# A change to a kernel

A Trainium2 kernel in Tile. Each change is traced through the code before it is run; then its result is given, and at the end why.

## The inputs

From the reference program:

~~~python
kernel_name = 'mk_conv_preact_d2_conv_nhwc384_e00607'
def setup_inputs(seed: int = 0):
    np.random.seed(seed)
    _w = jnp.asarray
    def _rec_inputs():
        import jax
        import jax.numpy as jnp
        _gk = jax.random.key(seed)
        x = -0.000357 + 1 * jax.random.normal(jax.random.fold_in(_gk, 1), (16, 56, 56, 384), jnp.float32)
        return x
    x = _rec_inputs()
    def _L0_conv_setup():
        import math
        import jax, jax.numpy as jnp
        import numpy as np
        WINDOW = 7
        N_HEAD = 12
        DIM_HEAD = 32
        DIM = 384
        SHIFT = True
        BATCH, H, W = (16, 56, 56)
        def _create_mask(ws, d, upper_lower, left_right):
            m = np.zeros((ws * ws, ws * ws), dtype=np.float32)
            if upper_lower:
                m[-d * ws:, :-d * ws] = 1
                m[:-d * ws, -d * ws:] = 1
            if left_right:
                m = m.reshape(ws, ws, ws, ws)
                m[:, -d:, :, :-d] = float('-inf')
                m[:, :-d, :, -d:] = float('-inf')
                m = m.reshape(ws * ws, ws * ws)
            return m
        _D = WINDOW // 2
        UL_MASK = jnp.asarray(_create_mask(WINDOW, _D, True, False) > 0)
        LR_MASK = jnp.asarray(_create_mask(WINDOW, _D, False, True) > 0)
        def _pos_index():
            idx = np.stack(np.meshgrid(np.arange(WINDOW), np.arange(WINDOW), indexing='ij'), -1).reshape(-1, 2)
            dist = idx[None, :, :] - idx[:, None, :] + (WINDOW - 1)
            return jnp.asarray(dist[..., 0] * (2 * WINDOW - 1) + dist[..., 1])
        POS = _pos_index()
        key = jax.random.key(seed)
        k1, k2, k3, k4, k5 = jax.random.split(key, 5)
        scale = 1.0 / math.sqrt(DIM)
        return {'x': jax.random.normal(k1, (BATCH, H, W, DIM), dtype=jnp.float32), 'w_qkv': jax.random.normal(k2, (3 * N_HEAD * DIM_HEAD, DIM), dtype=jnp.float32) * scale, 'w_out': jax.random.normal(k3, (DIM, N_HEAD * DIM_HEAD), dtype=jnp.float32) * scale, 'b_out': jax.random.normal(k4, (DIM,), dtype=jnp.float32) * 0.01, 'rel_pos_table': jax.random.normal(k5, ((2 * WINDOW - 1) ** 2, N_HEAD), dtype=jnp.float32) * 0.02}
    _L0_conv_all = _L0_conv_setup()
    _L0_conv_in = {k: v for k, v in _L0_conv_all.items() if k in ('w_qkv', 'w_out', 'b_out', 'rel_pos_table', )}
    del _L0_conv_all
    def _L1_conv_setup():
        import jax, jax.numpy as jnp
        import numpy as np
        from jax import lax
        key = jax.random.key(seed)
        k1, k2 = jax.random.split(key)
        x = jax.random.normal(k1, (16, 112, 112, 384), dtype=jnp.float32)
        w = jax.random.normal(k2, (3, 3, 384, 1), dtype=jnp.float32)
        return {'x': x, 'w': w}
    _L1_conv_all = _L1_conv_setup()
    _L1_conv_in = {k: v for k, v in _L1_conv_all.items() if k in ('w', )}
    del _L1_conv_all
    return {
        "x": x,
        "L0_conv_w_qkv": _L0_conv_in["w_qkv"],
        "L0_conv_w_out": _L0_conv_in["w_out"],
        "L0_conv_b_out": _L0_conv_in["b_out"],
        "L0_conv_rel_pos_table": _L0_conv_in["rel_pos_table"],
        "L1_conv_w": _L1_conv_in["w"],
    }
~~~

## The kernel

This version passes the check below.

~~~python
import math
from contextlib import ExitStack
import concourse.bass as bass
import concourse.tile as tile
from concourse import mybir
from concourse.masks import make_identity
from concourse._compat import with_exitstack
F32 = mybir.dt.float32
AF = mybir.ActivationFunctionType
ALU = mybir.AluOpType
AX = mybir.AxisListType
WIN = 7
SHIFT = WIN // 2
GROUPS = 32
EPS = 1e-5
NEG = -1.0e30
def group_blocks(nch, gsize, P=128):
    n = nch // P
    return [
        (k, m)
        for m in range(n)
        for k in range(n)
        if (k * P) // gsize <= ((m + 1) * P - 1) // gsize and (m * P) // gsize <= ((k + 1) * P - 1) // gsize
    ]
@with_exitstack
def kernel_body(
    ctx: ExitStack,
    tc: tile.TileContext,
    x: bass.AP,
    w_qkv: bass.AP,
    w_out: bass.AP,
    b_out: bass.AP,
    rel_table: bass.AP,
    w_dw: bass.AP,
    gmat: bass.AP,
    wmask: bass.AP,
    out: bass.AP,
):
    nc = tc.nc
    P = 128
    B, H, W, C = x.shape
    NH = rel_table.shape[1]
    D = C // NH
    NC = C // P
    HPC = P // D
    T = WIN * WIN
    NS = H // WIN
    NW = W // WIN
    ST = WIN * W
    UW = 4
    UPS = NW // UW
    NU = NS * UPS
    HT = 64
    BR = 14
    NB = H // BR
    R = W + SHIFT
    LT = 2 * W
    NL = -(-ST // LT)
    QT = HT + T
    OT = 2 * W
    LG = 2
    QSCALE = 1.0 / math.sqrt(D)
    REL = 2 * WIN - 1
    GS = C // GROUPS
    const = ctx.enter_context(tc.tile_pool(name="const", bufs=1))
    dram = ctx.enter_context(tc.tile_pool(name="dram", bufs=3, space=bass.MemoryType.DRAM))
    xpool = ctx.enter_context(tc.tile_pool(name="x", bufs=12))
    io = ctx.enter_context(tc.tile_pool(name="io", bufs=3))
    two = ctx.enter_context(tc.tile_pool(name="two", bufs=2))
    vpool = ctx.enter_context(tc.tile_pool(name="v", bufs=5))
    ptpool = ctx.enter_context(tc.tile_pool(name="pt", bufs=4))
    bpool = ctx.enter_context(tc.tile_pool(name="xb", bufs=2))
    opool = ctx.enter_context(tc.tile_pool(name="o", bufs=5))
    ypool = ctx.enter_context(tc.tile_pool(name="y", bufs=2))
    small = ctx.enter_context(tc.tile_pool(name="small", bufs=2))
    ps_s = ctx.enter_context(tc.tile_pool(name="ps_s", bufs=1, space=bass.MemoryType.PSUM))
    ps = ctx.enter_context(tc.tile_pool(name="ps", bufs=4, space=bass.MemoryType.PSUM))
    def bank(name):
        return ps.tile([P, 512], F32, tag="mm", name=name)
    ident = const.tile([P, P], F32, tag="ident", name="ident")
    make_identity(nc, ident)
    bo_sb = const.tile([P, NC], F32, tag="bo", name="bo_sb")
    power = const.tile([P, 1], F32, tag="power", name="power")
    wq_t = const.tile([P, NC, 3 * C], F32, tag="wq", name="wq_t")
    wo_t = const.tile([P, NC, C], F32, tag="wo", name="wo_t")
    dw_t = const.tile([P, NC, 9], F32, tag="dw", name="dw_t")
    bias = const.tile([P, 2, NH, 2, T], F32, tag="bias", name="bias")
    xn = const.tile([P, NC, NW, HT], F32, tag="xn", name="xn")
    qk = const.tile([P, 2 * NC, ST + HT - T], F32, tag="qk", name="qk")
    vt = const.tile([P, NC, NW, HT], F32, tag="vt", name="vt")
    xls = [const.tile([P, NL, C], F32, tag=f"xl{n}", name=f"xl{n}") for n in range(2)]
    es = [const.tile([P, NH, 2, HT], F32, tag=f"e{n}", name=f"e{n}") for n in range(2)]
    hps = [const.tile([P, BR + 2, W + 2], F32, tag=f"hp{n}", name=f"hp{n}") for n in range(2)]
    spare = [
        *(e.rearrange("q h w k -> q (h w k)").rearrange("q (t c) -> q t c", c=C) for e in es),
        *(a.rearrange("p c w t -> p (c w t)").rearrange("p (t c) -> p t c", c=C) for a in (xn, vt)),
    ]
    def clear():
        for xl in xls:
            nc.gpsimd.memset(xl[:, NL - 1, :], 0.0)
        for t in spare:
            nc.gpsimd.memset(t[:, NL - 1, :], 0.0)
    def clear_more():
        nc.gpsimd.memset(power, -0.5)
        for t in (qk[:, :, ST:], *hps):
            nc.gpsimd.memset(t, 0.0)
    def clear_again():
        for t in spare:
            nc.vector.memset(t, 0.0)
    staged = []
    def fetch_weights():
        rows = [w[r * P : (r + 1) * P, :] for w in (w_qkv, w_out) for r in range(w.shape[0] // P)]
        for n in range(0, len(rows), NC):
            wl = xpool.tile([P, NC, ST], F32, tag="x", name=f"wl_{n}")
            for k in range(NC):
                nc.scalar.dma_start(wl[:, k, :C], rows[n + k])
            staged.append(wl)
    def load_weights(n):
        for k in range(NC):
            pw = bank(f"pw_{n}_{k}")
            for c in range(NC):
                nc.tensor.transpose(pw[:, c * P : (c + 1) * P], staged[n][:, k, c * P : (c + 1) * P], ident)
            dst, r = (wq_t, NC * n + k) if n < NC else (wo_t, k)
            copy = nc.scalar.copy if k == 1 else nc.vector.tensor_copy
            copy(dst[:, :, r * P : (r + 1) * P], pw[:, : NC * P].rearrange("p (c q) -> p c q", c=NC))
    def load_depthwise():
        wl = [io.tile([P, LG, C], F32, tag="io", name=f"dwl{n}")[:9, 0, :] for n in range(3)]
        nc.scalar.dma_start(wl[0], w_dw.rearrange("a b c o -> (a b) (c o)"))
        for c in range(NC):
            nc.scalar.dma_start(bo_sb[:, c : c + 1], b_out[c * P : (c + 1) * P].unsqueeze(1))
        nc.vector.tensor_scalar(wl[1], wl[0], -1.0, 1.0, ALU.max, ALU.min)
        nc.vector.tensor_scalar(wl[0], wl[1], 0.0, None, ALU.is_gt)
        nc.vector.tensor_scalar(wl[2], wl[1], 0.0, None, ALU.is_lt)
        nc.vector.tensor_tensor(wl[0], wl[0], wl[2], ALU.subtract)
        nc.vector.tensor_tensor(wl[0], wl[0], wl[1], ALU.subtract)
        nc.vector.tensor_tensor(wl[0], wl[0], wl[1], ALU.add)
        pw = bank("pdw")
        for c in range(NC):
            nc.tensor.transpose(pw[:, c * 9 : (c + 1) * 9], wl[0][:, c * P : (c + 1) * P], ident[:9, :9])
        nc.vector.tensor_copy(dw_t, pw[:, : NC * 9].rearrange("p (c t) -> p c t", c=NC))
    loaded_bias = []
    def load_bias(queue, first_q, last_q):
        if not loaded_bias:
            rel = ypool.tile([P, NC, WIN, R], F32, tag="y", name="rel").rearrange("q c h w -> q (c h w)")[:, : T * NH]
            nc.gpsimd.memset(rel, 0.0)
            loaded_bias.append(rel)
        rel = loaded_bias[0]
        flat = rel.rearrange("q (a n) -> q a n", a=WIN)
        for q in range(first_q, last_q):
            qr, qc = divmod(q, WIN)
            first = (WIN - 1 - qr) * REL + (WIN - 1 - qc)
            row = rel_table[first : first + 1, :]
            src = bass.AP(
                tensor=row.tensor,
                offset=row.offset,
                ap=[[NH, 1], [REL * NH, WIN], [1, WIN * NH]],
            )
            queue.dma_start(flat[q : q + 1], src)
        if last_q < T:
            return
        queue.dma_start(flat[HT : HT + T], flat[0:T])
        mask = ypool.tile([P, NC, WIN, R], F32, tag="y", name="mask").rearrange("q c h w -> q (c h w)")[:, : 2 * T]
        mask = mask.rearrange("q (v k) -> q v k", v=2)
        nc.gpsimd.memset(mask, 0.0)
        for w in range(2):
            queue.dma_start(mask[w * HT : w * HT + T], wmask[0:T, :, 0:T])
        loaded_bias.append(mask)
    def add_bias():
        rel, mask = loaded_bias
        rel_n = rel.rearrange("q (k j i) -> q i j k", j=NC, i=HPC)
        for v in range(2):
            for w in range(2):
                for i in range(HPC):
                    nc.vector.tensor_tensor(
                        bias[:, v, i * NC : (i + 1) * NC, w, :],
                        rel_n[:, i],
                        mask[:, v].unsqueeze(1).to_broadcast([P, NC, T]),
                        ALU.add,
                    )
    stats, coefs, parts = {}, {}, {}
    def norm_gather(key, queue):
        st = stats.pop(key)
        name = "%d_%d" % key
        mv = small.tile([P, NC, 2], F32, tag="mv", name=f"mv{name}")
        for c in range(NC):
            nc.vector.bn_aggr(mv[:, c, :], st[:, c].rearrange("p s k -> p (s k)"))
        if key[0]:
            nc.vector.tensor_tensor(mv[:, :, 0], mv[:, :, 0], bo_sb, ALU.add)
        by_channel = dram.tile([C, 2], F32, tag="mvd", name=f"mvd{name}")
        queue.dma_start(by_channel.rearrange("(c p) k -> p c k", p=P), mv)
        gt = small.tile([GROUPS, GS, 2], F32, tag="gt", name=f"gt{name}")
        queue.dma_start(gt.rearrange("g n k -> g (n k)"), by_channel.rearrange("(g n) k -> g (n k)", n=GS))
        parts[key] = gt
    def norm_scale(key, queue, pool=nc.gpsimd):
        gt = parts.pop(key)
        name = "%d_%d" % key
        g = small.tile([GROUPS, 4], F32, tag="g", name=f"g{name}")
        mean, var, rstd, shift = (g[:, n : n + 1] for n in range(4))
        dev = small.tile([GROUPS, GS], F32, tag="dev", name=f"dev{name}")
        def fold(x):
            n = GS
            while n > 1:
                half = n // 2
                pool.tensor_tensor(x[:, :half], x[:, :half], x[:, n - half : n], ALU.add)
                n -= half
        pool.tensor_copy(dev, gt[:, :, 0])
        fold(dev)
        pool.tensor_scalar(mean, dev[:, 0:1], 1.0 / GS, None, ALU.mult)
        pool.tensor_tensor(dev, gt[:, :, 0], mean.to_broadcast([GROUPS, GS]), ALU.subtract)
        pool.tensor_tensor(dev, dev, dev, ALU.mult)
        pool.tensor_tensor(dev, dev, gt[:, :, 1], ALU.add)
        fold(dev)
        pool.tensor_scalar(var, dev[:, 0:1], 1.0 / GS, EPS, ALU.mult, ALU.add)
        nc.gpsimd.tensor_tensor(rstd, var, power[:GROUPS], ALU.pow)
        pool.tensor_tensor(shift, mean, rstd, ALU.mult)
        pool.tensor_scalar(shift, shift, -1.0, None, ALU.mult)
        both = small.tile([GROUPS, GS, 2], F32, tag="both", name=f"both{name}")
        pool.tensor_copy(both, g[:, 2:4].unsqueeze(1).to_broadcast([GROUPS, GS, 2]))
        by_channel = dram.tile([C, 2], F32, tag="cod", name=f"cod{name}")
        queue.dma_start(by_channel.rearrange("(g n) k -> g (n k)", n=GS), both.rearrange("g n k -> g (n k)"))
        coef = small.tile([P, NC, 2], F32, tag="coef", name=f"coef{name}", bufs=4)
        queue.dma_start(coef, by_channel.rearrange("(c p) k -> p c k", p=P))
        coefs[key] = coef
    xs = {}
    def staging(s):
        if NS > s >= 2 and s < 2 + len(spare):
            return spare[s - 2]
        return xls[s % 2]
    def fetch(s):
        b, r = divmod(s, NS)
        xl = staging(s)
        first = r * WIN + SHIFT
        for odd in range(2):
            t, end = 0, (WIN + 1 - odd) // 2
            while t < end:
                row = (first + odd + 2 * t) % H
                n = min(end - t, (H - row + 1) // 2)
                rows = x[b, row : row + 2 * n - 1 : 2].rearrange("t w c -> w t c")
                here = xl[odd * W : (odd + 1) * W, t : t + n, :]
                for lo, hi in ((SHIFT, SHIFT + 48), (SHIFT + 48, W), (W, R)):
                    nc.sync.dma_start(here[lo - SHIFT : hi - SHIFT], rows[lo % W : (hi - 1) % W + 1])
                t += n
    def load(s, c):
        b, r = divmod(s, NS)
        if (0, b) not in stats:
            stats[0, b] = small.tile([P, NC, NS, 6], F32, tag="st0", name=f"st0_{b}", bufs=1)
        if c == 0:
            xs[s] = xpool.tile([P, NC, ST], F32, tag="x", name=f"x_{s}")
        pt = bank(f"pl_{s}_{c}")
        for t in range(NL):
            n = min(LT, max(ST - t * LT, HT + 1))
            nc.tensor.transpose(
                pt[:, t * LT : t * LT + n], staging(s)[:n, t, c * P : (c + 1) * P], ident[:n, :n]
            )
        nc.scalar.copy(
            xs[s][:, c, :].rearrange("p (w r c) -> p r w c", r=WIN, c=WIN),
            pt[:, :ST].rearrange("p (r w c) -> p r w c", w=NW, c=WIN),
        )
        nc.vector.bn_stats(stats[0, b][:, c, r, :], xs[s][:, c, :])
    vs, ots, pts, ys = {}, {}, {}, {}
    shifted = {}
    def normalize(s):
        coef = coefs[0, s // NS]
        for c in range(NC):
            nc.scalar.activation(
                xn[:, c, :, :T],
                xs[s][:, c, :].rearrange("p (w t) -> p w t", t=T),
                AF.Identity,
                bias=coef[:, c, 1:2],
                scale=coef[:, c, 0:1],
            )
    def query_key(s, m):
        pq = bank(f"pq_{s}_{m}")
        for c in range(NC):
            nc.tensor.matmul(
                pq[:, :ST].rearrange("p (w t) -> p w t", t=T),
                wq_t[:, c, m * P : (m + 1) * P],
                xn[:, c, :, :T],
                start=(c == 0),
                stop=(c == NC - 1),
            )
        nc.scalar.copy(qk[:, m, :ST], pq[:, :ST])
    def value(s, m):
        pv = bank(f"pv_{s}_{m}")
        for c in range(NC):
            nc.tensor.matmul(
                pv[:, :ST].rearrange("p (w t) -> p w t", t=T),
                wq_t[:, c, 2 * C + m * P : 2 * C + (m + 1) * P],
                xn[:, c, :, :T],
                start=(c == 0),
                stop=(c == NC - 1),
            )
        nc.scalar.copy(vt[:, m, :, :T], pv[:, :ST].rearrange("p (w t) -> p w t", t=T))
    def by_key(s, n):
        pk = bank(f"pk_{s}_{n}")
        for m in range(NC):
            nc.tensor.transpose(
                pk[:, m * P : (m + 1) * P], vt[:, m, 2 * n : 2 * n + 2].rearrange("p w t -> p (w t)"), ident
            )
        v = vpool.tile([P, C], F32, tag="v", name=f"v_{s}_{n}")
        nc.scalar.copy(v, pk[:, :C])
        vs[UPS * s + n // 2, n % 2] = v
    def scores(u):
        s, n = divmod(u, UPS)
        pp = ps_s.tile([P, HPC, 512], F32, tag="s", name=f"ps_{u}")
        for j in range(NC):
            for w in range(2):
                for r in range(2):
                    for i in range(HPC):
                        part = slice(i * D, (i + 1) * D)
                        q0 = (n * UW + 2 * r + w) * T
                        k0 = (2 * j + w) * T
                        nc.tensor.matmul(
                            pp[r * HT : (r + 1) * HT, i, k0 : k0 + T],
                            qk[part, j, q0 : q0 + HT],
                            qk[part, NC + j, q0 : q0 + T],
                            start=True,
                            stop=True,
                        )
        t = two.tile([P, HPC * NC * 2 * T], F32, tag="t", name=f"t_{u}", bufs=1)
        nc.vector.scalar_tensor_tensor(
            t.rearrange("q (i n) -> q i n", i=HPC),
            pp[:, :, : NC * 2 * T],
            QSCALE,
            bias[:, int(s % NS == NS - 1)].rearrange("q (i j) w k -> q i (j w k)", i=HPC),
            ALU.mult,
            ALU.add,
        )
        tr = t.rearrange("q (n k) -> q n k", k=T)
        top = small.tile([P, 2 * NH], F32, tag="top", name=f"top_{u}")
        nc.vector.tensor_reduce(top, tr, AX.X, ALU.max)
        nc.vector.tensor_tensor(tr, tr, top.unsqueeze(2).to_broadcast([P, 2 * NH, T]), ALU.subtract)
        shifted[u] = tr
    def softmax(u):
        e = es[u % 2].rearrange("q h w k -> q (h w) k")[:, :, :T]
        nc.scalar.activation(e, shifted.pop(u), AF.Exp)
        total = small.tile([P, 2 * NH], F32, tag="total", name=f"total_{u}")
        nc.vector.tensor_reduce(total, e, AX.X, ALU.add)
        inv = small.tile([P, 2 * NH], F32, tag="inv", name=f"inv_{u}")
        nc.vector.reciprocal(inv, total)
        nc.vector.tensor_tensor(e, e, inv.unsqueeze(2).to_broadcast([P, 2 * NH, T]), ALU.mult)
    def transpose(u, j):
        pp = bank(f"pp_{u}_{j}")
        for i in range(HPC):
            nc.tensor.transpose(
                pp[:, i * P : i * P + QT],
                es[u % 2][:QT, i * NC + j].rearrange("q w k -> q (w k)"),
                ident[:QT, :QT],
            )
        pt = ptpool.tile([P, HPC * 2, T], F32, tag="pt", name=f"pt_{u}_{j}")
        nc.scalar.copy(pt, pp.rearrange("k (n q) -> k n q", q=HT)[:, :, :T])
        pts[u, j] = pt
    def attend(u):
        s, n = divmod(u, UPS)
        if n == 0:
            ots[s] = two.tile([P, NC, ST], F32, tag="ot", name=f"ot_{s}")
        po = [bank(f"po_{u}_{w}") for w in range(2)]
        for j in range(NC):
            pt = pts.pop((u, j))
            for r in range(2):
                for i in range(HPC):
                    for w in range(2):
                        h = HPC * j + i
                        keys = slice(w * HT, w * HT + T)
                        nc.tensor.matmul(
                            po[w][i * D : (i + 1) * D, (2 * j + r) * T : (2 * j + r + 1) * T],
                            vs[u, r][keys, h * D : (h + 1) * D],
                            pt[keys, 2 * i + r, :],
                            start=True,
                            stop=True,
                        )
        ot = ots[s][:, :, n * UW * T : (n + 1) * UW * T].rearrange("p j (r w q) -> p j r w q", r=2, w=2)
        for w in range(2):
            nc.scalar.copy(
                ot[:, :, :, w, :], po[w][:, : NC * 2 * T].rearrange("p (j r q) -> p j r q", j=NC, r=2)
            )
    def project(s, m):
        b, r = divmod(s, NS)
        if (1, b) not in stats:
            stats[1, b] = small.tile([P, NC, NS, 6], F32, tag="st1", name=f"st1_{b}", bufs=1)
        if m == 0:
            ys[s] = ypool.tile([P, NC, WIN, R], F32, tag="y", name=f"y_{s}")
        py = bank(f"py_{s}_{m}")
        for c in range(NC):
            nc.tensor.matmul(
                py[:, :ST],
                wo_t[:, c, m * P : (m + 1) * P],
                ots[s][:, c, :],
                start=(c == 0),
                stop=(c == NC - 1),
            )
        view = ys[s][:, m, :, SHIFT:R]
        nc.vector.tensor_tensor(
            view.rearrange("p r (w c) -> p w r c", c=WIN),
            py[:, :ST].rearrange("p (w r c) -> p w r c", r=WIN, c=WIN),
            xs[s][:, m, :].rearrange("p (w r c) -> p w r c", r=WIN, c=WIN),
            ALU.add,
        )
        nc.vector.bn_stats(stats[1, b][:, m, r, :], view)
        if m == NC - 1:
            if b not in mids:
                mids[b] = dram.tile([P, NC, H, R], F32, tag="mid", name=f"mid_{b}")
            del xs[s]
            yt = ys.pop(s)
            nc.gpsimd.tensor_copy(yt[:, :, :, 0:SHIFT], yt[:, :, :, W:R])
            r0 = r * WIN + SHIFT
            n = min(WIN, H - r0)
            nc.gpsimd.dma_start(mids[b][:, :, r0 : r0 + n, :], yt[:, :, 0:n, :])
            if n < WIN:
                nc.gpsimd.dma_start(mids[b][:, :, 0 : WIN - n, :], yt[:, :, n:WIN, :])
    mids, bands, outs, centers = {}, {}, {}, {}
    def center(b):
        coef = coefs[1, b]
        pool = nc.gpsimd
        cen = small.tile([P, NC, 2], F32, tag="cen", name=f"cen_{b}")
        pool.tensor_tensor(cen[:, :, 0], coef[:, :, 0], bo_sb, ALU.mult)
        pool.tensor_tensor(coef[:, :, 1], coef[:, :, 1], cen[:, :, 0], ALU.add)
        pool.tensor_tensor(cen, coef, dw_t[:, :, 4].unsqueeze(2).to_broadcast([P, NC, 2]), ALU.mult)
        pool.tensor_scalar(cen[:, :, 0], cen[:, :, 0], 1.0, None, ALU.add)
        pool.tensor_tensor(cen[:, :, 1], cen[:, :, 1], bo_sb, ALU.add)
        centers[b] = cen
    def band(b, k, c):
        lo, hi = max(k * BR - 1, 0), min((k + 1) * BR + 1, H)
        at = lo - (k * BR - 1)
        xb = bpool.tile([P, BR + 2, R], F32, tag="xb", name=f"xb_{b}_{k}_{c}")
        rows = xb[:, at : at + hi - lo, :]
        nc.sync.dma_start(rows, mids[b][:, c, lo:hi, :])
        bands[b, k, c] = (xb, rows, at, hi - lo)
    count, padded = [0], {}
    def pad(b, k, c):
        coef, cen = coefs[1, b], centers[b]
        xb, rows, at, n = bands.pop((b, k, c))
        hp = hps[count[0] % 2]
        count[0] += 1
        if k == 0:
            nc.gpsimd.memset(hp[:, 0, :], 0.0)
        if k == NB - 1:
            nc.gpsimd.memset(hp[:, BR + 1, :], 0.0)
        nc.scalar.activation(
            hp[:, at : at + n, 1 : W + 1],
            rows[:, :, 0:W],
            AF.Identity,
            bias=coef[:, c, 1:2],
            scale=coef[:, c, 0:1],
        )
        padded[b, k, c] = (hp, xb)
    def middle(b, k, c):
        hp, xb = padded[b, k, c]
        acc = opool.tile([P, BR, W], F32, tag="o", name=f"o_{b}_{k}_{c}")
        nc.scalar.activation(
            acc,
            xb[:, 1 : BR + 1, 0:W],
            AF.Identity,
            bias=centers[b][:, c, 1:2],
            scale=centers[b][:, c, 0:1],
        )
        outs[b, k, c] = acc
    def tap(b, k, c, t):
        dy, dx = divmod(t, 3)
        acc = outs[b, k, c]
        hp, _ = padded[b, k, c]
        nc.vector.scalar_tensor_tensor(
            acc, hp[:, dy : dy + BR, dx : dx + W], dw_t[:, c, t : t + 1], acc, ALU.mult, ALU.add
        )
    def store(b, k, g):
        todo = range(g * LG, min((g + 1) * LG, BR * W // OT))
        flat = [outs[b, k, c].rearrange("p h w -> p (h w)") for c in range(NC)]
        xo = io.tile([P, LG, C], F32, tag="io", name=f"xo_{b}_{k}_{g}")
        for n, t in enumerate(todo):
            po = bank(f"px_{b}_{k}_{t}")
            for c in range(NC):
                nc.tensor.transpose(po[:OT, c * P : (c + 1) * P], flat[c][:, t * OT : (t + 1) * OT], ident)
            nc.scalar.copy(xo[:OT, n, :], po[:OT, :C])
        n = len(todo)
        first = k * BR * W + g * LG * OT
        rows = out[b].rearrange("h w c -> (h w) c")[first : first + n * OT, :]
        nc.sync.dma_start(rows.rearrange("(t p) c -> p t c", p=OT), xo[:OT, :n])
    side = {}
    def at(when, f, *args):
        side.setdefault(int(when), []).append((when, f, args))
    def plan_conv(p, first, step, lead, late, queue):
        at(first, norm_gather, (1, p), queue)
        at(first + 0.1, norm_scale, (1, p), queue)
        at(first + 0.2, center, p)
        first += lead
        for n in range(NB * NC):
            k, c = divmod(n, NC)
            when = first + step * n
            at(when - 1.3 * step, band, p, k, c)
            at(when - 0.65 * step, pad, p, k, c)
            at(when - 0.45 * step, middle, p, k, c)
            for i, t in enumerate((0, 1, 2, 3, 5, 6, 7, 8)):
                at(when + step * i / 8, tap, p, k, c, t)
            if c == NC - 1:
                tiles = -(-BR * W // OT // LG)
                for g in range(tiles):
                    at(when + step + late + 0.3 * g, store, p, k, g)
    def plan_load(b):
        for r in range(NS):
            when = NU * (b - 1) + max(1.3 + 1.2 * r, 2 * r - 3.9)
            if r < 2:
                at(max(NU * (b - 1) - 3 + 1.5 * r, 0.1 * r), fetch, b * NS + r)
            for c in range(NC):
                at(when + 0.9 * c / NC, load, b * NS + r, c)
            if r + 2 < NS:
                at(when + 0.7, fetch, b * NS + r + 2)
        at(when + 0.8, norm_gather, (0, b), nc.gpsimd)
        at(when + 0.9, norm_scale, (0, b), nc.gpsimd)
    def heavy(u):
        s, half = divmod(u, UPS)
        if half == 0:
            todo = [[] for _ in range(2 * NC)]
            if s + 1 < B * NS:
                for m in range(2 * NC):
                    todo[m].append((query_key, (s + 1, m)))
            for n, m in enumerate((0, 1, 4, 5)):
                todo[m].append((by_key, (s, n)))
            if s > 0 and s % NS == 0:
                todo += [[(project, (s - 1, m))] for m in range(NC)]
        else:
            todo = [[] for _ in range(NC)]
            if s + 1 < B * NS:
                for m in range(NC):
                    todo[m].append((value, (s + 1, m)))
            if s > 0 and s % NS:
                todo += [[(project, (s - 1, m))] for m in range(NC)]
            else:
                todo.append([])
            if s + 2 < B * NS:
                todo[min(NC + 1, len(todo) - 1)].append((normalize, (s + 2,)))
        return todo
    def run(todo):
        for f, args in todo:
            f(*args)
    with tc.manual_schedule():
        clear()
        for s in range(2 + len(spare)):
            fetch(s)
        fetch_weights()
        clear_more()
        load_bias(nc.gpsimd, 0, 38)
        for s in range(NS):
            for c in range(NC):
                load(s, c)
            if s + 2 + len(spare) < NS:
                fetch(s + 2 + len(spare))
            if s % 2 and s > 1:
                load_weights(s // 2 - 1)
        norm_gather((0, 0), nc.sync)
        clear_again()
        norm_scale((0, 0), nc.sync, nc.vector)
        load_bias(nc.gpsimd, 38, T)
        load_weights(NC)
        load_depthwise()
        add_bias()
        normalize(0)
        run([(query_key, (0, m)) for m in range(2 * NC)])
        scores(0)
        run([(value, (0, m)) for m in range(NC)])
        normalize(1)
        softmax(0)
        for b in range(1, B):
            plan_load(b)
            plan_conv(b - 1, NU * b + 1, 1.3 if b < B - 1 else 1.1, 3, 0.6, nc.gpsimd)
        for u in range(B * NU):
            todo = heavy(u)
            light = [(w, f, a) for w, f, a in sorted(side.pop(u, []), key=lambda i: i[0])]
            if u + 1 < B * NU:
                scores(u + 1)
            slots = max(len(todo), NC + 1)
            for i in range(slots):
                if i < len(todo):
                    run(todo[i])
                if i == NC - 1 and u + 1 < B * NU:
                    softmax(u + 1)
                if i < NC:
                    transpose(u, i)
                elif i == NC:
                    attend(u)
                while light and light[0][0] - u <= (i + 1) / slots:
                    _, g, a = light.pop(0)
                    g(*a)
            for _, g, a in light:
                g(*a)
        run([(project, (B * NS - 1, m)) for m in range(NC)])
        plan_conv(B - 1, B * NU, 1.0, 1.3, 0.1, nc.sync)
        for _, g, a in sorted((i for u in side for i in side[u]), key=lambda i: i[0]):
            g(*a)
_INS = ["x", "L0_conv_w_qkv", "L0_conv_w_out", "L0_conv_b_out", "L0_conv_rel_pos_table", "L1_conv_w"]
def kernel(**inputs):
    import numpy as _np
    import concourse.bacc as _bacc
    import concourse.tile as _tile
    from concourse import mybir as _mybir
    from concourse.bass_utils import run_bass_kernel_spmd as _run
    nc = _bacc.Bacc("TRN2", target_bir_lowering=False, num_devices=1)
    given = {name: _np.ascontiguousarray(inputs[name]) for name in _INS}
    C = given["x"].shape[3]
    gs = C // GROUPS
    ch = _np.arange(128)
    given["gmat"] = _np.stack(
        [
            ((k * 128 + ch[:, None]) // gs == (m * 128 + ch[None, :]) // gs) / _np.float32(gs)
            for k, m in group_blocks(C, gs)
        ],
        axis=1,
    ).astype(_np.float32)
    win, tok = _np.divmod(_np.arange(2 * WIN * WIN), WIN * WIN)
    low = tok >= (WIN - SHIFT) * WIN
    other = win[:, None] != win[None, :]
    given["wmask"] = _np.where(
        _np.stack([other, other | (low[:, None] != low[None, :])], axis=1), _np.float32(NEG), _np.float32(0)
    )
    arrays, args = {}, []
    for name, a in given.items():
        arrays[f"in_{name}_dram"] = a
        args.append(nc.dram_tensor(f"in_{name}_dram", a.shape, _mybir.dt.from_np(a.dtype), kind="ExternalInput").ap())
    shape = given["x"].shape
    args.append(nc.dram_tensor("out_0_dram", shape, F32, kind="ExternalOutput").ap())
    with _tile.TileContext(nc) as tc:
        kernel_body(tc, *args)
    r = _run(nc, [arrays], core_ids=[0])
    return r.results[0]["out_0_dram"]
~~~

## The check

Each version is built for the chip and then run in the instruction-level simulator with its race detector on. The run must end, and the outputs must be finite and agree with the reference within bounds. A version can fail by a data race, a semaphore race, a deadlock, NaN or inf, wrong values, a read of memory that it has not written, or a refusal by the build. The simulator fills memory that was never written with NaN and refuses most reads of bytes that still belong to an earlier tile. Tile gives a tile its slot at its first write; tiles of one tag take their slots in the order in which the code first writes them, while other ready work may be reordered; a deadlock over slots is found when the kernel is built. The race detector takes semaphore waits and drains, with what follows from them, as order. Queue order serves between TensorE's matmuls and transposes, except in the row-tile case below; on another engine it does not order a compute instruction's write after an earlier compute instruction's read, whatever the distance. It also counts as data races, when nothing orders them, two engines on one PSUM bank and 32-partition quadrant, reads included; two matmuls from different row tiles of one tiling mode into one bank and quadrant; and two Pool instructions in which different Q7 cores both read or both write the same 16 partitions, the cores being counted from each operand's start partition. A wait on an engine's compute instruction covers its earlier compute instructions. Most reads of SBUF or PSUM bytes last written under another tensor's name are refused, padding included.

## Change 1, to the kernel above

~~~diff
--- before.py
+++ after.py
@@ -6,6 +6,7 @@
 from concourse.masks import make_identity
 from concourse._compat import with_exitstack
 F32 = mybir.dt.float32
+I32 = mybir.dt.int32
 AF = mybir.ActivationFunctionType
 ALU = mybir.AluOpType
 AX = mybir.AxisListType
@@ -62,13 +63,14 @@
     QSCALE = 1.0 / math.sqrt(D)
     REL = 2 * WIN - 1
     GS = C // GROUPS
+    LIMIT = 1600.0
     const = ctx.enter_context(tc.tile_pool(name="const", bufs=1))
     dram = ctx.enter_context(tc.tile_pool(name="dram", bufs=3, space=bass.MemoryType.DRAM))
-    xpool = ctx.enter_context(tc.tile_pool(name="x", bufs=12))
+    xpool = ctx.enter_context(tc.tile_pool(name="x", bufs=11))
     io = ctx.enter_context(tc.tile_pool(name="io", bufs=3))
     two = ctx.enter_context(tc.tile_pool(name="two", bufs=2))
     vpool = ctx.enter_context(tc.tile_pool(name="v", bufs=5))
-    ptpool = ctx.enter_context(tc.tile_pool(name="pt", bufs=4))
+    ptpool = ctx.enter_context(tc.tile_pool(name="pt", bufs=3))
     bpool = ctx.enter_context(tc.tile_pool(name="xb", bufs=2))
     opool = ctx.enter_context(tc.tile_pool(name="o", bufs=5))
     ypool = ctx.enter_context(tc.tile_pool(name="y", bufs=2))
@@ -81,6 +83,10 @@
     make_identity(nc, ident)
     bo_sb = const.tile([P, NC], F32, tag="bo", name="bo_sb")
     power = const.tile([P, 1], F32, tag="power", name="power")
+    ones = const.tile([P, P], F32, tag="ones", name="ones")
+    far = const.tile([P, NC, UW * T], F32, tag="far", name="far")
+    seen = const.tile([P, B], F32, tag="seen", name="seen")
+    again = const.tile([P, 1], I32, tag="again", name="again")
     wq_t = const.tile([P, NC, 3 * C], F32, tag="wq", name="wq_t")
     wo_t = const.tile([P, NC, C], F32, tag="wo", name="wo_t")
     dw_t = const.tile([P, NC, 9], F32, tag="dw", name="dw_t")
@@ -102,6 +108,9 @@
             nc.gpsimd.memset(t[:, NL - 1, :], 0.0)
     def clear_more():
         nc.gpsimd.memset(power, -0.5)
+        nc.gpsimd.memset(ones, 1.0)
+        nc.gpsimd.memset(far, 0.0)
+        nc.gpsimd.memset(seen, 0.0)
         for t in (qk[:, :, ST:], *hps):
             nc.gpsimd.memset(t, 0.0)
     def clear_again():
@@ -139,7 +148,7 @@
             nc.tensor.transpose(pw[:, c * 9 : (c + 1) * 9], wl[0][:, c * P : (c + 1) * P], ident[:9, :9])
         nc.vector.tensor_copy(dw_t, pw[:, : NC * 9].rearrange("p (c t) -> p c t", c=NC))
     loaded_bias = []
-    def load_bias(queue, first_q, last_q):
+    def load_bias(queue, first_q, last_q, fast):
         if not loaded_bias:
             rel = ypool.tile([P, NC, WIN, R], F32, tag="y", name="rel").rearrange("q c h w -> q (c h w)")[:, : T * NH]
             nc.gpsimd.memset(rel, 0.0)
@@ -148,7 +157,7 @@
         flat = rel.rearrange("q (a n) -> q a n", a=WIN)
         for q in range(first_q, last_q):
             qr, qc = divmod(q, WIN)
-            first = (WIN - 1 - qr) * REL + (WIN - 1 - qc)
+            first = qr * REL + qc if fast else (WIN - 1 - qr) * REL + (WIN - 1 - qc)
             row = rel_table[first : first + 1, :]
             src = bass.AP(
                 tensor=row.tensor,
@@ -165,9 +174,12 @@
         for w in range(2):
             queue.dma_start(mask[w * HT : w * HT + T], wmask[0:T, :, 0:T])
         loaded_bias.append(mask)
-    def add_bias():
+    def add_bias(fast):
         rel, mask = loaded_bias
         rel_n = rel.rearrange("q (k j i) -> q i j k", j=NC, i=HPC)
+        if fast:
+            rel_n = rel_n[:, :, :, ::-1]
+        loaded_bias.clear()
         for v in range(2):
             for w in range(2):
                 for i in range(HPC):
@@ -196,6 +208,8 @@
         name = "%d_%d" % key
         g = small.tile([GROUPS, 4], F32, tag="g", name=f"g{name}")
         mean, var, rstd, shift = (g[:, n : n + 1] for n in range(4))
+        if key[0]:
+            var = seen[:GROUPS, key[1] : key[1] + 1]
         dev = small.tile([GROUPS, GS], F32, tag="dev", name=f"dev{name}")
         def fold(x):
             n = GS
@@ -223,7 +237,7 @@
         coefs[key] = coef
     xs = {}
     def staging(s):
-        if NS > s >= 2 and s < 2 + len(spare):
+        if NS > s >= 2 and s < 2 + len(spare) and staged:
             return spare[s - 2]
         return xls[s % 2]
     def fetch(s):
@@ -258,7 +272,7 @@
         )
         nc.vector.bn_stats(stats[0, b][:, c, r, :], xs[s][:, c, :])
     vs, ots, pts, ys = {}, {}, {}, {}
-    shifted = {}
+    raw, shifted, sums, news = {}, {}, {}, []
     def normalize(s):
         coef = coefs[0, s // NS]
         for c in range(NC):
@@ -300,7 +314,7 @@
         v = vpool.tile([P, C], F32, tag="v", name=f"v_{s}_{n}")
         nc.scalar.copy(v, pk[:, :C])
         vs[UPS * s + n // 2, n % 2] = v
-    def scores(u):
+    def scores(u, fast):
         s, n = divmod(u, UPS)
         pp = ps_s.tile([P, HPC, 512], F32, tag="s", name=f"ps_{u}")
         for j in range(NC):
@@ -309,14 +323,19 @@
                     for i in range(HPC):
                         part = slice(i * D, (i + 1) * D)
                         q0 = (n * UW + 2 * r + w) * T
-                        k0 = (2 * j + w) * T
+                        row, col = (w, r) if fast else (r, w)
+                        k0 = (2 * j + col) * T
                         nc.tensor.matmul(
-                            pp[r * HT : (r + 1) * HT, i, k0 : k0 + T],
-                            qk[part, j, q0 : q0 + HT],
-                            qk[part, NC + j, q0 : q0 + T],
+                            pp[row * HT : (row + 1) * HT, i, k0 : k0 + T],
+                            qk[part, NC * fast + j, q0 : q0 + HT],
+                            qk[part, NC * (not fast) + j, q0 : q0 + T],
                             start=True,
                             stop=True,
                         )
+        raw[u] = pp
+    def softmax(u, fast):
+        s = u // UPS
+        pp = raw[u]
         t = two.tile([P, HPC * NC * 2 * T], F32, tag="t", name=f"t_{u}", bufs=1)
         nc.vector.scalar_tensor_tensor(
             t.rearrange("q (i n) -> q i n", i=HPC),
@@ -326,14 +345,20 @@
             ALU.mult,
             ALU.add,
         )
+        shifted[u] = t
+        if fast:
+            return
         tr = t.rearrange("q (n k) -> q n k", k=T)
         top = small.tile([P, 2 * NH], F32, tag="top", name=f"top_{u}")
         nc.vector.tensor_reduce(top, tr, AX.X, ALU.max)
         nc.vector.tensor_tensor(tr, tr, top.unsqueeze(2).to_broadcast([P, 2 * NH, T]), ALU.subtract)
-        shifted[u] = tr
-    def softmax(u):
+    def exponential(u, fast):
+        t = shifted.pop(u)
+        if fast:
+            nc.scalar.activation(es[u % 2].rearrange("k h w q -> k (h w q)")[:, : NH * 2 * T], t, AF.Exp)
+            return
         e = es[u % 2].rearrange("q h w k -> q (h w) k")[:, :, :T]
-        nc.scalar.activation(e, shifted.pop(u), AF.Exp)
+        nc.scalar.activation(e, t.rearrange("q (n k) -> q n k", k=T), AF.Exp)
         total = small.tile([P, 2 * NH], F32, tag="total", name=f"total_{u}")
         nc.vector.tensor_reduce(total, e, AX.X, ALU.add)
         inv = small.tile([P, 2 * NH], F32, tag="inv", name=f"inv_{u}")
@@ -350,13 +375,31 @@
         pt = ptpool.tile([P, HPC * 2, T], F32, tag="pt", name=f"pt_{u}_{j}")
         nc.scalar.copy(pt, pp.rearrange("k (n q) -> k n q", q=HT)[:, :, :T])
         pts[u, j] = pt
-    def attend(u):
+    def by_head(u):
+        flat = es[u % 2].rearrange("k h w q -> k (h w q)")[:, : NH * 2 * T]
+        return flat.rearrange("k (h r q) -> k h r q", h=NH, r=2)
+    def add_up(u, beside):
+        e = by_head(u)
+        pp = raw[beside]
+        su = pp[:, :NC, NC * 2 * T : NC * 2 * T + UW * T]
+        for j in range(NC):
+            for i in range(HPC):
+                for w in range(2):
+                    keys = slice(w * HT, w * HT + T)
+                    nc.tensor.matmul(
+                        su[i * D : (i + 1) * D, j].rearrange("p (r w q) -> p r w q", r=2, w=2)[:, :, w],
+                        ones[keys, :D],
+                        e[keys, i * NC + j],
+                        start=True,
+                        stop=True,
+                    )
+        sums[u] = su
+    def attend(u, fast):
         s, n = divmod(u, UPS)
         if n == 0:
             ots[s] = two.tile([P, NC, ST], F32, tag="ot", name=f"ot_{s}")
         po = [bank(f"po_{u}_{w}") for w in range(2)]
         for j in range(NC):
-            pt = pts.pop((u, j))
             for r in range(2):
                 for i in range(HPC):
                     for w in range(2):
@@ -365,15 +408,33 @@
                         nc.tensor.matmul(
                             po[w][i * D : (i + 1) * D, (2 * j + r) * T : (2 * j + r + 1) * T],
                             vs[u, r][keys, h * D : (h + 1) * D],
-                            pt[keys, 2 * i + r, :],
+                            by_head(u)[keys, i * NC + j, r] if fast else pts[u, j][keys, 2 * i + r, :],
                             start=True,
                             stop=True,
                         )
-        ot = ots[s][:, :, n * UW * T : (n + 1) * UW * T].rearrange("p j (r w q) -> p j r w q", r=2, w=2)
+        ot = ots[s][:, :, n * UW * T : (n + 1) * UW * T]
+        by_window = ot.rearrange("p j (r w q) -> p j r w q", r=2, w=2)
         for w in range(2):
             nc.scalar.copy(
-                ot[:, :, :, w, :], po[w][:, : NC * 2 * T].rearrange("p (j r q) -> p j r q", j=NC, r=2)
-            )
+                by_window[:, :, :, w, :], po[w][:, : NC * 2 * T].rearrange("p (j r q) -> p j r q", j=NC, r=2)
+            )
+        if not fast:
+            return
+        su = sums.pop(u)
+        ln, inv, left = (
+            ptpool.tile([P, NC, UW * T], F32, tag="pt", name=f"{name}_{u}") for name in ("ln", "inv", "left")
+        )
+        nc.scalar.activation(ln, su, AF.Ln)
+        nc.scalar.activation(inv, ln, AF.Exp, scale=-1.0)
+        nc.gpsimd.tensor_tensor(ln, ln, ln, ALU.mult)
+        nc.gpsimd.tensor_scalar(ln, ln, LIMIT, None, ALU.max)
+        nc.gpsimd.tensor_tensor(far, far, ln, ALU.add)
+        news.append((su, inv, left, ot))
+    def divide():
+        su, inv, left, ot = news.pop()
+        nc.vector.scalar_tensor_tensor(left, su, -1.0, inv, ALU.mult, ALU.mult)
+        nc.vector.scalar_tensor_tensor(left, left, 2.0, inv, ALU.add, ALU.mult)
+        nc.vector.tensor_tensor(ot, ot, left, ALU.mult)
     def project(s, m):
         b, r = divmod(s, NS)
         if (1, b) not in stats:
@@ -508,37 +569,85 @@
         at(when + 0.9, norm_scale, (0, b), nc.gpsimd)
     def heavy(u):
         s, half = divmod(u, UPS)
+        todo = [[] for _ in range(2 * NC)]
         if half == 0:
-            todo = [[] for _ in range(2 * NC)]
             if s + 1 < B * NS:
                 for m in range(2 * NC):
                     todo[m].append((query_key, (s + 1, m)))
-            for n, m in enumerate((0, 1, 4, 5)):
-                todo[m].append((by_key, (s, n)))
-            if s > 0 and s % NS == 0:
-                todo += [[(project, (s - 1, m))] for m in range(NC)]
+            for n in range(2):
+                todo[2 * n + 1].append((by_key, (s, 2 + n)))
         else:
-            todo = [[] for _ in range(NC)]
             if s + 1 < B * NS:
                 for m in range(NC):
                     todo[m].append((value, (s + 1, m)))
-            if s > 0 and s % NS:
-                todo += [[(project, (s - 1, m))] for m in range(NC)]
-            else:
-                todo.append([])
+            for m in range(NC):
+                todo[NC + m].append((project, (s, m)))
+            if s + 1 < B * NS:
+                for n in range(2):
+                    todo[NC + n].append((by_key, (s + 1, n)))
             if s + 2 < B * NS:
-                todo[min(NC + 1, len(todo) - 1)].append((normalize, (s + 2,)))
+                todo[NC + 1].append((normalize, (s + 2,)))
         return todo
     def run(todo):
         for f, args in todo:
             f(*args)
+    def plan(last_queue):
+        for b in range(1, B):
+            plan_load(b)
+            plan_conv(b - 1, NU * b, 1.3 if b < B - 1 else 1.1, 3, 0.6, nc.gpsimd)
+    def all_units(fast):
+        for m in range(2 * NC):
+            query_key(0, m)
+        scores(0, fast)
+        softmax(0, fast)
+        for m in range(NC):
+            value(0, m)
+        normalize(1)
+        exponential(0, fast)
+        for n in range(2):
+            by_key(0, n)
+        plan(nc.sync)
+        for u in range(B * NU):
+            todo = heavy(u)
+            light = [(w, f, a) for w, f, a in sorted(side.pop(u, []), key=lambda i: i[0])]
+            more = u + 1 < B * NU
+            if more:
+                scores(u + 1, fast)
+            else:
+                raw[u + 1] = ps_s.tile([P, HPC, 512], F32, tag="s", name=f"ps_{u + 1}")
+            if fast:
+                add_up(u, u + 1)
+            else:
+                for j in range(NC):
+                    transpose(u, j)
+            attend(u, fast)
+            if more:
+                softmax(u + 1, fast)
+            if fast:
+                divide()
+            for i in range(len(todo)):
+                run(todo[i])
+                if i == NC - 1 and more:
+                    exponential(u + 1, fast)
+                while light and light[0][0] - u <= (i + 1) / len(todo):
+                    _, g, a = light.pop(0)
+                    g(*a)
+            for _, g, a in light:
+                g(*a)
+        plan_conv(B - 1, B * NU, 1.0, 1.3, 0.1, nc.sync)
+        for _, g, a in sorted((i for u in side for i in side[u]), key=lambda i: i[0]):
+            g(*a)
+        side.clear()
     with tc.manual_schedule():
+        nc.scalar.preload_act_table_set("natural_log_exp_and_others")
         clear()
+        staged.append(None)
         for s in range(2 + len(spare)):
             fetch(s)
+        staged.clear()
         fetch_weights()
         clear_more()
-        load_bias(nc.gpsimd, 0, 38)
+        load_bias(nc.gpsimd, 0, 38, True)
         for s in range(NS):
             for c in range(NC):
                 load(s, c)
@@ -549,43 +658,43 @@
         norm_gather((0, 0), nc.sync)
         clear_again()
         norm_scale((0, 0), nc.sync, nc.vector)
-        load_bias(nc.gpsimd, 38, T)
+        load_bias(nc.gpsimd, 38, T, True)
         load_weights(NC)
         load_depthwise()
-        add_bias()
+        add_bias(True)
         normalize(0)
-        run([(query_key, (0, m)) for m in range(2 * NC)])
-        scores(0)
-        run([(value, (0, m)) for m in range(NC)])
-        normalize(1)
-        softmax(0)
-        for b in range(1, B):
-            plan_load(b)
-            plan_conv(b - 1, NU * b + 1, 1.3 if b < B - 1 else 1.1, 3, 0.6, nc.gpsimd)
-        for u in range(B * NU):
-            todo = heavy(u)
-            light = [(w, f, a) for w, f, a in sorted(side.pop(u, []), key=lambda i: i[0])]
-            if u + 1 < B * NU:
-                scores(u + 1)
-            slots = max(len(todo), NC + 1)
-            for i in range(slots):
-                if i < len(todo):
-                    run(todo[i])
-                if i == NC - 1 and u + 1 < B * NU:
-                    softmax(u + 1)
-                if i < NC:
-                    transpose(u, i)
-                elif i == NC:
-                    attend(u)
-                while light and light[0][0] - u <= (i + 1) / slots:
-                    _, g, a = light.pop(0)
-                    g(*a)
-            for _, g, a in light:
-                g(*a)
-        run([(project, (B * NS - 1, m)) for m in range(NC)])
-        plan_conv(B - 1, B * NU, 1.0, 1.3, 0.1, nc.sync)
-        for _, g, a in sorted((i for u in side for i in side[u]), key=lambda i: i[0]):
-            g(*a)
+        all_units(True)
+        worst = small.tile([P, 2], F32, tag="worst", name="worst")
+        nc.vector.tensor_reduce(worst[:, 0:1], far.rearrange("p c n -> p (c n)"), AX.X, ALU.max)
+        nc.vector.tensor_scalar(worst[:, 0:1], worst[:, 0:1], LIMIT * B * NU, None, ALU.is_le)
+        fine = small.tile([P, B], F32, tag="fine", name="fine")
+        nc.vector.tensor_scalar(fine, seen, 1.0e37, None, ALU.is_lt)
+        nc.vector.tensor_reduce(worst[:, 1:2], fine, AX.X, ALU.min)
+        pf = bank("pf")
+        nc.tensor.matmul(pf[:, 0:2], ones, worst, start=True, stop=True)
+        both = small.tile([P, 1], F32, tag="both_fine", name="both_fine")
+        nc.vector.tensor_reduce(both, pf[:, 0:2], AX.X, ALU.add)
+        nc.vector.tensor_scalar(again, both, -1.0, 2.0 * P, ALU.mult, ALU.add)
+    redo = nc.values_load(again[0:1, 0:1])
+    with tc.If(redo != 0):
+        with tc.manual_schedule():
+            staged.clear()
+            for kept in (xs, stats, coefs, parts, vs, ots, pts, ys, raw, shifted, sums, mids, bands, outs, centers, padded):
+                kept.clear()
+            clear_again()
+            load_bias(nc.gpsimd, 0, T, False)
+            add_bias(False)
+            for s in range(2):
+                fetch(s)
+            for s in range(NS):
+                for c in range(NC):
+                    load(s, c)
+                if s + 2 < NS:
+                    fetch(s + 2)
+            norm_gather((0, 0), nc.sync)
+            norm_scale((0, 0), nc.sync, nc.vector)
+            normalize(0)
+            all_units(False)
 _INS = ["x", "L0_conv_w_qkv", "L0_conv_w_out", "L0_conv_b_out", "L0_conv_rel_pos_table", "L1_conv_w"]
 def kernel(**inputs):
     import numpy as _np
~~~

### Trace

1. The hunks, in order.
- `I32`, `LIMIT = 1600.0`; `xpool` 12 to 11 slots, `ptpool` 4 to 3.
- New const tiles `ones`, `far` [128,3,196], `seen` [128,16], `again`; the first three are memset in `clear_more`.
- `load_bias`/`add_bias` take `fast`: a new table start and a reversed `k`.
- `norm_scale`: `var` goes to `seen` for layer 1.
- `staging` also needs `staged` non-empty.
- `scores` swaps q and k when fast and keeps `pp` in `raw`; the vector and Exp parts move to `softmax` and `exponential`.
- New `add_up`: matmuls into columns 294:490 of banks 0..2 of the `s` tile of unit u+1.
- `attend` reads `es` directly and adds `ln`, `inv`, `left` under tag `pt`; new `divide`.
- `heavy` is reordered; `plan_conv` starts at `NU * b`.
- Prologue: table preload, `staged.append(None)`, `staged.clear()`; an epilogue flag and a `tc.If` redo.

2. Constants: NH=12, D=32, NC=3, HPC=4, T=49, NS=8, UPS=2, NU=16, HT=64, ST=392, `len(spare)`=4.

3. `staging` in the prologue. Fetches 0..5 run with `staged=[None]`, so strips 2..5 go to `spare[0..3]`. After `staged.clear()`, `fetch_weights` appends 12 row blocks / 3 = 4 tiles at indices 0..3. The loads see a non-empty list and read the same spares, and `load_weights(0..3)` indexes correctly.

4. Eleven `x` slots in the prologue. The four `wl` tiles take 4 slots and `xs[0..6]` take 7, which makes 11. `xs[7]` needs a freed slot. `load_weights(0)` is issued after s=3 and `load_weights(1)` after s=5, both before `load(7, 0)`, so two slots are free by then.

In steady state, `load` of batch b strip r sits at offset max(1.3+1.2r, 2r-3.9), that is 1.3, 2.5, 3.7, 4.9, 6.1, 7.3, 8.5, 10.1. `project(s)` now runs in unit 2s+1. At offset 8.5 strips 0..3 are projected: 4 old and 7 new tiles make 11. At 10.1 strip 4 is projected too: 3 + 8 = 11. At 7.3, strips 0..2 are gone: 5 old and 6 new make 11. The count fits exactly.

5. Tag `pt` with 3 slots. The tile grows from 8·49·4 = 1568 B to 3·196·4 = 2352 B. `ln`, `inv` and `left` of unit u take the three slots, and `divide()` and the Pool add into `far` are issued before unit u+1 writes its own. SBUF change per partition: `x` −4704, `pt` 7056−6272 = +784, `ones` +512, `far` +2352, `seen` +64, `again` +4, small tiles under 200. The net is about −800 B before padding.

6. Fast bias. The reference entry is (kr−qr+6)·13 + (kc−qc+6). Partition p is now a key. It reads table rows pr·13+pc+a·13+c, and the reversal gives a=6−qr, c=6−qc. That equals (pr−qr+6)·13+(pc−qc+6), as required. The mask `low != low` is symmetric, so it holds when transposed.

7. `scores` when fast. The stationary operand is `qk[part, 3+j, q0:q0+64]`, the keys, with K=32 rows starting at partition 32i. The output is partitions w·64.., bank i, columns (2j+r)·49. Each row tile i writes its own bank i. The last q0 is 7·49=343, and 343+64 = 407 = ST+15, inside the zeroed tail. Exp writes `es` columns 0:1176 in order (i, j, r, q), which `by_head` reads as head `i*NC+j`.

8. `add_up`, operands. The lines are `ones[keys, :D]` and `e[keys, i*NC+j]` with `keys = slice(w*HT, w*HT+T)`. So w=0 starts at partition 0 and w=1 at partition 64, both with K=49 and M=32. The Trainium skill, page "TensorE: Matmul & The Clock Gate", says the row tile position follows the SBUF start partition of the operands and the column position follows the output's start partition. The two values of w are therefore two row tiles, of the same tile shape.

9. `add_up`, outputs. `su = pp[:, :NC, 294:490]`, and the output is `su[i*D:(i+1)*D, j]` viewed as (r w q) and cut at w. For u=0, j=0, i=0:
- w=0: row tile 0, bank 0 of `ps_1`, partitions 0..31, columns 294:343 and 392:441.
- w=1: row tile 64, bank 0, partitions 0..31, columns 343:392 and 441:490.

The bank is chosen by j and the quadrant by i; w only moves columns. The loop over w is innermost, so the two matmuls are neighbours on the TensorE queue. The same pairing repeats for all 12 (j, i) of every unit, up to u=255 in `ps_256`.

10. Does anything order the pair? Both are TensorE instructions with only queue order between them, and no other engine's instruction or semaphore wait stands between them in the loop. The Trainium skill, page "PSUM — Partial Sum Buffer", states that different row tiles cannot write one bank at the same time, that software must keep them apart, and that disjoint columns do not help. The check counts exactly this case as a data race. For contrast, `attend` has the same two row tiles, and `po = [bank(...) for w in range(2)]` gives each its own bank. `add_up` has no such split. Finding: a PSUM bank conflict, first at unit 0.

11. `add_up` against `scores(u+1)` in the same banks. The scores use K=32, M=64 and the sums K=49, M=32, which are different tile shapes, so the row-tile rule of one tiling mode does not clearly apply. `start=True` clears the written-bits of the bank, but every matmul there has `start=True` and overwrites, so the score data in columns 0:294 stay intact.

12. Readers of `pp`. ScalarE `Ln` reads `su`, then VectorE `softmax(u+1)` reads columns 0:294 and `divide` reads `su`, all in one tile. These are two engines on the same bank, and Tile serialises such pairs within one tensor. `left` takes `su` as its only PSUM input. The Pool operations touch only `ln` and `far` in SBUF, all from partition 0.

13. `by_key` and `vt`. `by_key(s, 2..3)` runs in unit 2s, before `value(s+1)` overwrites `vt` in unit 2s+1; `by_key(s+1, 0..1)` follows it at `todo[3..4]`. At most 4 `v` tiles are live of 5. `project(b·8−1)` in unit 16b−1 precedes `norm_gather((1, b−1))` at 16b.

14. The epilogue. `seen` is memset on all partitions before `fine` reads it. With every `ln²` below 1600, `far` = 256·1600 = 409600, exact in fp32, so `is_le` gives 1 and `again` = 256−256 = 0. The bodies of `preload_act_table_set` and `values_load` are left out, so no verdict rests on them.

15. Weighing. The slot counts of steps 4 and 5 close, and the indices of steps 6 and 7 agree with the reference. A refusal at build over the new epilogue or the exact slot fit is possible but not shown by any printed line. The conflict of steps 9 and 10 is present on every schedule and is met in the first `add_up`. The forecast is a data race: two row tiles writing one PSUM bank and quadrant.

Verdict before the run: it fails with a data race (chance of passing: 6 in 100).

### Result

The version failed with a data race.

~~~text
PsumBankConflict: PSUM bank conflict (core 0): PE WRITE(ps_1_682) and the earlier PE WRITE(ps_1_682) both use PSUM bank 0, partitions 0-31, and nothing orders them: the earlier instruction is PE instruction #265 and engine PE is only synchronized with PE instructions through #210. PSUM collision: two Tensor Engine matmuls from different row tiles (stationary operands at SBUF partitions 0 and 64, tiling mode 64x32) write the same PSUM bank quadrant (partitions 0-31 and 0-31) without ordering. The PE array runs different row tiles of one tiling mode concurrently; on trn2 this is NRT error 1004 (PSUM_COLLISION) at 4 or more fp32 columns per matmul and silently wrong sums at 1-2 columns.
Prior Instruction I-731 :  PE Matmult wait:S[Activation_49]>=44 out=[dt.float32@ps_1_682_set+294:[[2048, 32], [98, 2], [1, 49]]] in=[dt.float32@e0_113_set:[[1536, 49], [1, 98]], dt.float32@ones_100_set:[[128, 49], [1, 32]]] start_tensor_calc=True stop_tensor_calc=True tile_size=(64, 32) tile_position=(0, 0) 
Current Instruction I-732 :  PE Matmult out=[dt.float32@ps_1_682_set+343:[[2048, 32], [98, 2], [1, 49]]] in=[dt.float32@e0_113_set+98304:[[1536, 49], [1, 98]], dt.float32@ones_100_set+8192:[[128, 49], [1, 32]]] start_tensor_calc=True stop_tensor_calc=True tile_size=(64, 32) tile_position=(64, 0) 
~~~

## Trying a fix

Steps 9 and 10 of the trace found this fault. I-731 (position (0, 0), `ps_1` column 294) and I-732 (position (64, 0), column 343) are w=0 and w=1 of `add_up(0, 1)` at j=0, i=0: bank 0, partitions 0-31, tile size (64, 32). Each row tile needs banks of its own, which bank 2r+w supplies.

~~~diff
--- before.py
+++ after.py
@@ -85,5 +85,5 @@
     power = const.tile([P, 1], F32, tag="power", name="power")
     ones = const.tile([P, P], F32, tag="ones", name="ones")
-    far = const.tile([P, NC, UW * T], F32, tag="far", name="far")
+    far = const.tile([P, UW, NC * T], F32, tag="far", name="far")
     seen = const.tile([P, B], F32, tag="seen", name="seen")
     again = const.tile([P, 1], I32, tag="again", name="again")
@@ -382,16 +382,17 @@
         e = by_head(u)
         pp = raw[beside]
-        su = pp[:, :NC, NC * 2 * T : NC * 2 * T + UW * T]
+        su = pp[:, :, NC * 2 * T : NC * 3 * T]
         for j in range(NC):
-            for i in range(HPC):
-                for w in range(2):
-                    keys = slice(w * HT, w * HT + T)
-                    nc.tensor.matmul(
-                        su[i * D : (i + 1) * D, j].rearrange("p (r w q) -> p r w q", r=2, w=2)[:, :, w],
-                        ones[keys, :D],
-                        e[keys, i * NC + j],
-                        start=True,
-                        stop=True,
-                    )
+            for r in range(2):
+                for i in range(HPC):
+                    for w in range(2):
+                        keys = slice(w * HT, w * HT + T)
+                        nc.tensor.matmul(
+                            su[i * D : (i + 1) * D, 2 * r + w, j * T : (j + 1) * T],
+                            ones[keys, :D],
+                            e[keys, i * NC + j, r],
+                            start=True,
+                            stop=True,
+                        )
         sums[u] = su
     def attend(u, fast):
@@ -423,5 +424,5 @@
         su = sums.pop(u)
         ln, inv, left = (
-            ptpool.tile([P, NC, UW * T], F32, tag="pt", name=f"{name}_{u}") for name in ("ln", "inv", "left")
+            ptpool.tile([P, UW, NC * T], F32, tag="pt", name=f"{name}_{u}") for name in ("ln", "inv", "left")
         )
         nc.scalar.activation(ln, su, AF.Ln)
@@ -435,5 +436,6 @@
         nc.vector.scalar_tensor_tensor(left, su, -1.0, inv, ALU.mult, ALU.mult)
         nc.vector.scalar_tensor_tensor(left, left, 2.0, inv, ALU.add, ALU.mult)
-        nc.vector.tensor_tensor(ot, ot, left, ALU.mult)
+        by_query = ot.rearrange("p j (b q) -> p j b q", q=T)
+        nc.vector.tensor_tensor(by_query, by_query, left.rearrange("p b (j q) -> p j b q", q=T), ALU.mult)
     def project(s, m):
         b, r = divmod(s, NS)
~~~

Row tile 0 now writes banks 0 and 2, row tile 64 banks 1 and 3, in columns 294:441 beside the scores. Tile sizes stay 588 floats, and the last multiply restores the order (j, r, w, q). The risks are the four-dimensional views there, the scores' matmuls of another tiling mode in the same banks, and any race or wrong value hidden behind the early stop. The failing version was built, so slots closed; passing is somewhat likelier than not. Chance of passing: 64 in 100.

The patched version passed the check.

The run confirms that bank 2r+w separates the two row tiles and the check met no second fault behind the early stop; the patched version was not run on a chip. The patch cures the fault: the two row tiles write separate banks and no wait is added. Banks of their own are one way to meet the rule; a wait that orders each pair would meet it too. It gives up one matmul for both r, so `add_up` issues 48 matmuls of 49 columns per unit in place of 24 of 98. No other printed place needs mending.

## Why change 1 failed

Matmuls from different row tiles of one tiling mode may run at the same time, so without an ordering wait or an explicit drain between them they must not write one PSUM bank and quadrant. The check states this rule, and the Trainium skill, page "PSUM — Partial Sum Buffer", agrees, with error 1004 from 4 fp32 columns per matmul. These write 98, so a chip would be expected to raise that error (not run). Before the change `add_up` did not exist.

The trace in hindsight. Steps 8 to 10 decided it, and they hold.

Step 14 left `preload_act_table_set` and `values_load` unjudged. The failing version was built with them, and the patched version, which leaves them and the 11 slots unchanged, ran to the end, so that doubt and the 11-slot fit of step 4 are settled for this check. Step 11 left open the sums sharing banks with `scores(u + 1)` under another tile shape. The patched version keeps that sharing and the check accepts it, which settles nothing about the chip.

To carry over. When new matmuls take operands from different start partitions with one tile shape, list bank and quadrant for each output and check that the index choosing the row tile also chooses the PSUM bank or the quadrant, or that a wait or an explicit drain orders the matmuls. Disjoint columns in one bank and quadrant do not separate them.
